# A change to a kernel

A Trainium2 kernel in raw Bass. Each change is traced through the code before it is run; then its result is given, and at the end why.

## The inputs

From the reference program:

~~~python
kernel_name = 'mk_adaln_ffn_d1_seqx_r2_9873a9'
~~~

The reference program's inputs, by name, type and shape:

~~~text
x: float32 [8, 512, 2048]
itok_B_3_7: int32 [8]
L0_cond_A: float32 [8, 2048, 16]
L0_cond_B: float32 [8, 16, 2048]
L0_ffn_weight: float32 [2048, 2048]
L0_ffn_bias: float32 [2048]
L0_ffn_gate_w: float32 [8, 2048]
L0_ffn_in_channel_scale: float32 [8, 2048]
L0_ffn_out_channel_scale: float32 [8, 2048]
~~~

## The kernel

This version passes the check below.

~~~python
from contextlib import ExitStack
import concourse.bass as bass
from concourse import mybir
P = 128
F32 = mybir.dt.float32
F16 = mybir.dt.float16
BF16 = mybir.dt.bfloat16
I32 = mybir.dt.int32
FP8 = mybir.dt.float8e4
ALU = mybir.AluOpType
ACT = mybir.ActivationFunctionType
AX = mybir.AxisListType
def adaln_ffn(nc, x, ids, lora_a, lora_b, weight, bias, gate_w, ics, ocs, out):
    NB, S, H = x.shape
    NA, O, R = lora_a.shape
    E = gate_w.shape[0]
    C = H // P
    T = S // P
    QW = 512
    Q = O // QW
    CQ = C // Q
    RE = R * E
    BW = R + E
    CT = 32
    PARTS = 3
    K2 = PARTS * PARTS * E
    UN = Q * T
    WT = O // P
    HALF = C // 2
    OSB = 4
    NPRE = 3
    XTB = 12
    GQ = 2 * CQ
    G = C // GQ
    assert CQ * CT == P and BW <= CT and XTB == GQ + CQ
    assert RE == P and NA * R == P and H == O and Q * CQ == C and CQ == T == 4 and NB == 8
    x_v = x.rearrange("b (t p) h -> b p t h", p=P)
    out_v = out.rearrange("b (t p) h -> b p t h", p=P)
    a_v = lora_a.rearrange("a (p c) r -> p a (c r)", c=C)
    w_v = weight.rearrange("(w p) h -> w p h", p=P)
    with ExitStack() as ctx:
        def sb(name, shape, dt):
            return ctx.enter_context(nc.sbuf_tensor(name, shape, dt))
        def ps(name, shape, dt):
            return ctx.enter_context(nc.psum_tensor(name, shape, dt))
        def sem(name):
            return ctx.enter_context(nc.semaphore(name))
        wt = sb("sign_w_T", [P, C // 2, O], F16)
        wt8 = wt[:].bitcast(FP8).rearrange("p c (o b) -> p c b o", b=2)
        xb = sb("x_rows", [P, 2, T, H], F32)
        bc = sb("bx_weights", [P, C, NA, R], F32)
        bcur = sb("bx_logit_weights_now", [P, 2, C, CT], F32)
        acol = sb("a_cols", [P, NA, C, R], F32)
        icss = sb("in_scale_scaled", [P, E, C], F32)
        icsb = sb("in_scale_entry", [P, E * C], F32)
        g = sb("g_parts", [P, 2, 2, C, RE], F16)
        gtmp = sb("g_full", [P, 2, CQ, RE], F32)
        m = sb("m_rows", [P, O], F32)
        xT = sb("x_T", [P, XTB, T, P], F32)
        biasb = sb("bias_rows", [P, O], F32)
        oparts = sb("out_scale_stack", [K2, O], BF16)
        pT = sb("p_T", [P, 2, T, P], F32)
        rT = sb("r_T", [K2, 2, T, P], BF16)
        scaled = sb("scaled", [P, OSB, QW], F32)
        sgn = scaled[:].rearrange("p n q -> p (n q)")[:, 0:H // 2].bitcast(FP8).rearrange("p (n h) -> p n h", n=2)
        sgnw = scaled[:].rearrange("p n q -> p (n q)")[:, 0:H // 2].bitcast(F16).rearrange("p (n h) -> p n h", n=2)
        brows = m
        erows = xT[:].rearrange("p c t n -> p (c t n)")[0:2 * E, 0:H]
        ecols = erows.rearrange("e (p c) -> e c p", c=C)
        ident = sb("ident", [P, P], F32)
        ident16 = sb("ident16", [P, P], F16)
        identb = sb("identb", [P, P], BF16)
        rw = sb("b_to_logits", [P, NA, E], F32)
        ga = sb("gate_a", [P, E], F32)
        diag = sb("adapter_diag", [P, NA], F32)
        absmax = sb("absmax", [P, NA + 1], F32)
        rowmax = sb("rowmax", [NA + 1, 2], F32)
        pow2 = sb("pow2", [P, NA + 1], F32)
        upscale = sb("upscale", [P, NA + 1], F32)
        unscale = sb("unscale", [P, NA], F32)
        unow = sb("unscale_now", [P, 2], F32)
        idrow = sb("id_row", [1, NB], I32)
        number = sb("number", [1, NB], I32)
        numberf = sb("number_f", [1, NB], F32)
        idf = sb("id_f", [1, NB], F32)
        key = sb("key", [1, NB], F32)
        pairs = sb("pairs", [1, 3, NB, NB], F32)
        rank = sb("rank", [1, NB], F32)
        sortedf = sb("sorted_f", [1, 2, NB], F32)
        order = sb("order", [1, NB], I32)
        adapter = sb("adapter", [1, NB], I32)
        isnew = sb("is_new", [1, NB], I32)
        mx = sb("logit_max", [P, T], F32)
        sm = sb("exp_sum", [P, T], F32)
        rs = sb("exp_sum_inv", [P, T], F32)
        rt = sb("routing", [P, T, E], F32)
        rparts = sb("routing_parts", [P, T, PARTS, PARTS, E], BF16)
        pn = sb("p_rows", [P, T, R, E], F32)
        ofull = pT[:, 0, 0, :]
        op16 = [pT[:, 0, 1 + i, 0:P // 2].bitcast(BF16) for i in range(PARTS)]
        accs = pn[:].rearrange("p t r e -> p (t r e)")
        fold = sb("tile_fold", [P, BW], F32)
        folds = sb("tile_folds", [P, NA, BW], F32)
        foldnow = sb("tile_fold_now", [P, 2, BW], F32)
        spread = sb("rank_spread", [P, CT], F32)
        psM = ps("ps_m", [P, QW], F32)
        psT = ps("ps_x_T", [P, 2, QW], F32)
        psPre = ps("ps_pre", [P, NPRE, QW], F32)
        psOs = ps("ps_oscale", [P, QW], F32)
        psP = ps("ps_p_T", [P, T, P], F32)
        psA = psP[:].rearrange("p t n -> p (t n)")
        psM2 = [psM[:], psPre[:, NPRE - 1]]
        psB = [*psM2, psT[:, 0], psT[:, 1]]
        acc = psA[:, 0:T * BW].rearrange("p (t w) -> p t w", t=T)
        spare = [psA[:, T * BW + i * T * E:T * BW + (i + 1) * T * E].rearrange("p (t e) -> p t e", t=T) for i in range(3)]
        ex, rtp, rd = spare
        psR = psT[:, 0, 0:QW // 2].bitcast(BF16).rearrange("p (t n) -> p t n", t=T)
        psMax = psPre[:, 1, 0:P]
        psE = psOs[:, 0:C * 2 * E].rearrange("p (c e) -> p c e", c=C)
        psW = [psPre[:, 0].bitcast(F16).rearrange("p (c n) -> p c n", c=HALF),
               psOs[:].bitcast(F16).rearrange("p (c n) -> p c n", c=HALF)]
        ids_in = sem("ids_in")
        number_ok = sem("number_ok")
        sort_step = sem("sort_step")
        order_ok = sem("order_ok")
        gate_in = sem("gate_in")
        ics_in = sem("ics_in")
        etr_done = sem("etr_done")
        ics_ok = sem("ics_ok")
        bias_in = sem("bias_in")
        ocs_in = sem("ocs_in")
        a_in = sem("a_in")
        b_in = sem("b_in")
        w_in = [sem(f"w_in{i}") for i in range(4)]
        x_in = [[sem(f"x_in{i}_{q}") for q in range(Q)] for i in range(2)]
        stored = [[[sem(f"stored{i}_{q}_{h}") for h in range(2)] for q in range(Q)] for i in range(2)]
        osplit = sem("osplit")
        ostack_in = sem("ostack_in")
        ident_ok = sem("ident_ok")
        opart_ok = sem("opart_ok")
        max_ok = sem("max_ok")
        amax_done = sem("amax_done")
        rowpow_ok = sem("rowpow_ok")
        powmm_done = sem("powmm_done")
        bcur_zero = sem("bcur_zero")
        fold_ok = sem("fold_ok")
        gcols_ok = sem("gcols_ok")
        gtiles_done = sem("gtiles_done")
        gtiles_ok = sem("gtiles_ok")
        ga_done = sem("ga_done")
        prep = sem("prep")
        rw_ok = sem("rw_ok")
        scale_ok = sem("scale_ok")
        ics_scaled = sem("ics_scaled")
        icsb_ok = sem("icsb_ok")
        gfold_done = sem("gfold_done")
        spread_ok = sem("spread_ok")
        btr_done = sem("btr_done")
        bt_ok = sem("bt_ok")
        folds_ok = sem("folds_ok")
        sign_ok = sem("sign_ok")
        wtr_done = sem("wtr_done")
        wt_ok = sem("wt_ok")
        bcur_ok = sem("bcur_ok")
        gfull_ok = sem("gfull_ok")
        ghigh_ok = sem("ghigh_ok")
        glow_ok = sem("glow_ok")
        xtr_done = sem("xtr_done")
        xT_ok = sem("xT_ok")
        bx_done = sem("bx_done")
        acc_ok = sem("acc_ok")
        fold_done = sem("fold_done")
        m_done = sem("m_done")
        m_ok = sem("m_ok")
        chain = sem("chain")
        exp_in = sem("exp_in")
        exp_ok = sem("exp_ok")
        rp_ok = sem("rp_ok")
        pr_done = sem("pr_done")
        pT_ok = sem("pT_ok")
        rT_ok = sem("rT_ok")
        pre_done = sem("pre_done")
        os_done = sem("os_done")
        oscale_ok = sem("oscale_ok")
        mul_done = sem("mul_done")
        xbias_ok = sem("xbias_ok")
        out_ok = sem("out_ok")
        pool_out_ok = sem("pool_out_ok")
        block = ctx.enter_context(nc.Block())
        FIRST = {1: 5, 2: 7, 3: 9, 4: 11, 5: 13, 6: 15, 11: 16, 12: 17, 13: 18, 15: 19}
        SECOND = {0: 4, 1: 6, 2: 8, 3: 10, 4: 12, 5: 14}
        assert sorted([*FIRST.values(), *SECOND.values()]) == list(range(CQ, C + CQ))
        GROUP = {3: 0, 7: 1}
        FOLD = 7
        TAKE = FOLD + 1
        PTR = UN - 2
        GSLOT = {8: 0, 9: 1, 12: 2, 14: 3}
        SOFT = {FOLD: ([], ["max"]), FOLD + 1: (["shift"], []), FOLD + 2: (["sum"], ["inverse", "routing"]),
                FOLD + 3: (["rows", "part 0"], ["rest 0", "part 1"]), FOLD + 4: (["rest 1", "part 2"], [])}
        SOFTMAX_OPS = [op for s in sorted(SOFT) for ops in SOFT[s] for op in ops]
        X_LOAD = {2: 0, 4: 1, 6: 2, 8: 3}
        SPLIT = {2: 3, 4: Q, 5: Q + 1, 6: Q + 2, 7: Q + 3}
        POOL_TS = (0, 2)
        def bank(k, s):
            return k.at(UN, s) % NPRE
        M_CHUNKS = {1: range(0, 5), 2: range(5, 10), 3: range(10, C)}
        def dve_tiles(s):
            return sum(i % T not in POOL_TS for i in range(s + 1))
        def pool_tiles(s):
            return s + 1 - dve_tiles(s)
        def os_bank(ahead, s):
            return psM[:] if not ahead and s % 2 else psOs[:]
        def unit(table, s, ahead, ahead2):
            u = table.get(s)
            return None if u is None or not (ahead if u < C else ahead2) else u
        class Step:
            def __init__(self, k):
                self.k, self.par = k, k % 2
            def at(self, per, c):
                return per * self.k + c
            def half(self, per, c):
                return self.k // 2 * per + c
        def entries(body):
            for k in range(NB):
                body(Step(k), k < NB - 1, k < NB - 2)
        @block.sync
        def _(sp):
            def entry(dram, k):
                at = order[0:1, k:k + 1] if isinstance(k, int) else order[0:1, bass.ds(k, 1)]
                b = sp.value_load(at, min_val=0, max_val=NB - 1)
                return dram[bass.ds(b, 1)].rearrange("b p t h -> (b p) t h")
            halves = [slice(0, T // 2), slice(T // 2, T)]
            def store_half(dst, par, q, h, tiles):
                sp.dma_start(dst[:, tiles, q * QW:(q + 1) * QW],
                             xb[:, par, tiles, q * QW:(q + 1) * QW]).then_inc(stored[par][q][h], 16)
            def load_half(src, par, q, h):
                sp.dma_start(xb[:, par, halves[h], q * QW:(q + 1) * QW],
                             src[:, halves[h], q * QW:(q + 1) * QW]).then_inc(x_in[par][q], 16)
            def load_x(src, par, q):
                for h in range(2):
                    load_half(src, par, q, h)
            sp.dma_start(idrow[:], ids.rearrange("(a b) -> a b", a=1)).then_inc(ids_in, 16)
            sp.dma_start(acol[:].rearrange("p a c r -> p a (c r)"), a_v).then_inc(a_in, 16)
            for w in range(WT):
                if w == 1:
                    sp.dma_start(brows[:], lora_b.rearrange("a r i -> (a r) i")).then_inc(b_in, 16)
                if w == 2:
                    sp.wait_ge(order_ok, 3)
                    first = entry(x_v, 0)
                if w in X_LOAD:
                    load_x(first, 0, X_LOAD[w])
                if w == 4:
                    sp.dma_start(ofull, ocs.rearrange("e (j n) -> (e j) n", n=P)).then_inc(ocs_in, 16)
                if w >= 4:
                    sp.wait_ge(sign_ok, w - 3)
                sp.dma_start(xb[:, 1, w % 4, :], w_v[w]).then_inc(w_in[w % 4], 16)
            sp.dma_start(biasb[:], bias.rearrange("(a o) -> a o", a=1).broadcast_to([P, O])).then_inc(bias_in, 16)
            sp.wait_ge(opart_ok, 3)
            for i in range(PARTS):
                for jj in range(PARTS):
                    row = (i * PARTS + jj) * E
                    sp.dma_start(oparts[row:row + E, :].rearrange("e (j n) -> e j n", n=P),
                                 op16[jj]).then_inc(ostack_in, 16)
            sp.wait_ge(sign_ok, WT)
            second = entry(x_v, 1)
            for q in range(Q):
                load_x(second, 1, q)
            def last_block(k, here, q):
                for t in range(T):
                    if q == Q - 1 or t % 2 == 1:
                        sp.wait_ge(out_ok, k.at(UN, OSB + dve_tiles(T * q + t)))
                        sp.wait_ge(pool_out_ok, pool_tiles(T * q + t))
                        store_half(here, k.par, q, t // 2, slice(t, t + 1) if q == Q - 1 else halves[t // 2])
            def refill(k, after, q, h):
                sp.wait_ge(stored[k.par][q][h], k.half(16, 16))
                load_half(after, k.par, q, h)
            def body(k, ahead, ahead2):
                here = entry(out_v, k.at(1, 0))
                after = entry(x_v, k.at(1, 2)) if ahead2 else None
                for q in range(Q):
                    if not ahead:
                        last_block(k, here, q)
                        continue
                    for h in range(2):
                        sp.wait_ge(out_ok, k.at(UN, OSB + T * q + halves[h].stop))
                        store_half(here, k.par, q, h, halves[h])
                        if ahead2 and (q, h) != (0, 0):
                            refill(k, after, *((q, 0) if h else (q - 1, 1)))
                if ahead2:
                    refill(k, after, Q - 1, 1)
            entries(body)
            for par in range(2):
                for q in range(Q):
                    for h in range(2):
                        more = 1 if par == 1 and q == Q - 1 else 0
                        sp.wait_ge(stored[par][q][h], 16 * (NB // 2 + more))
        @block.gpsimd
        def _(pool):
            nc.gpsimd.memset(ident[:], 0.0).then_inc(ident_ok, 1)
            pool.wait_ge(ident_ok, 1)
            nc.gpsimd.affine_select(out=ident[:], in_=ident[:], compare_op=ALU.not_equal, fill=1.0, base=0,
                                    pattern=[[-1, P]], channel_multiplier=1).then_inc(ident_ok, 1)
            pool.wait_ge(ident_ok, 2)
            nc.gpsimd.tensor_copy(ident16[:], ident[:]).then_inc(ident_ok, 1)
            nc.gpsimd.tensor_copy(identb[:], ident[:]).then_inc(ident_ok, 1)
            nc.gpsimd.iota(number[:], pattern=[[1, NB]], base=0, channel_multiplier=0).then_inc(number_ok, 1)
            nc.gpsimd.memset(bcur[:], 0.0).then_inc(bcur_zero, 1)
            for jj in range(CQ):
                sl = slice(jj * CT, jj * CT + BW)
                if jj == 0:
                    nc.gpsimd.tensor_copy(fold[:], ident[:, sl]).then_inc(fold_ok, 1)
                else:
                    pool.wait_ge(fold_ok, jj)
                    nc.gpsimd.tensor_tensor(fold[:], fold[:], ident[:, sl], ALU.add).then_inc(fold_ok, 1)
            pool.wait_ge(fold_ok, CQ)
            nc.gpsimd.tensor_copy(folds[:, :, 0:R], fold[:, 0:R].unsqueeze(1).broadcast_to([P, NA, R])).then_inc(fold_ok, 1)
            def adapter_of(k):
                at = adapter[0:1, k:k + 1] if isinstance(k, int) else adapter[0:1, bass.ds(k, 1)]
                return pool.value_load(at, min_val=0, max_val=NA - 1)
            pool.wait_ge(order_ok, 3)
            a01 = [adapter_of(0), adapter_of(1)]
            pool.wait_ge(scale_ok, 1)
            pool.wait_ge(ics_ok, 1)
            nc.gpsimd.tensor_tensor(icss[:], icss[:], upscale[:, NA:NA + 1].unsqueeze(2).broadcast_to([P, E, C]),
                                    ALU.mult).then_inc(ics_scaled, 1)
            pool.wait_ge(ics_scaled, 1)
            def scale_for(a, count, before):
                if before is not None:
                    pool.wait_ge(gfull_ok, before)
                nc.gpsimd.tensor_tensor(icsb[:], icss[:].rearrange("p e c -> p (e c)"),
                                        upscale[:, bass.ds(a, 1)].broadcast_to([P, E * C]), ALU.mult).then_inc(icsb_ok, 1)
                pool.wait_ge(icsb_ok, count)
            def g_full(a, grp):
                cols = acol[:, bass.ds(a, 1)].rearrange("p a c r -> p (a c) r")[:, grp * CQ:(grp + 1) * CQ, :]
                nc.gpsimd.tensor_tensor(gtmp[:, grp % 2].rearrange("p c (r e) -> p c r e", e=E),
                                        cols.unsqueeze(3).broadcast_to([P, CQ, R, E]),
                                        icsb[:].rearrange("p (e c) -> p c e", e=E)[:, grp * CQ:(grp + 1) * CQ]
                                        .unsqueeze(2).broadcast_to([P, CQ, R, E]), ALU.mult).then_inc(gfull_ok, 1)
            def take_weights(a, par):
                nc.gpsimd.tensor_copy(foldnow[:, par], folds[:, bass.ds(a, 1)].rearrange("p a w -> p (a w)")).then_inc(bcur_ok, 1)
                nc.gpsimd.tensor_copy(bcur[:, par, :, 0:R],
                                      bc[:, :, bass.ds(a, 1), :].rearrange("p c a w -> p c (a w)")).then_inc(bcur_ok, 1)
                nc.gpsimd.tensor_copy(unow[:, par:par + 1], unscale[:, bass.ds(a, 1)]).then_inc(bcur_ok, 1)
            for b in range(2):
                for grp in range(Q):
                    if grp == 0:
                        scale_for(a01[b], b + 1, Q * b if b else None)
                    if 4 * b + grp >= 2:
                        pool.wait_ge(glow_ok, 4 * b + grp - 1)
                    g_full(a01[b], grp)
                    if 4 * b + grp == 2:
                        pool.wait_ge(folds_ok, 1)
                        pool.wait_ge(fold_ok, CQ + 1)
                        take_weights(a01[0], 0)
                    if 4 * b + grp == 3:
                        take_weights(a01[1], 1)
            def add_bias(par, q):
                for t in range(T):
                    xs = xb[:, par, t, q * QW:(q + 1) * QW]
                    nc.gpsimd.tensor_tensor(xs, xs, biasb[:, q * QW:(q + 1) * QW], ALU.add).then_inc(xbias_ok, 1)
            pool.wait_ge(bias_in, 16)
            for q in range(Q):
                pool.wait_ge(xtr_done, CQ * (q + 1))
                add_bias(0, q)
            def body(k, ahead, ahead2):
                if ahead2:
                    a = adapter_of(k.at(1, 2))
                def next_g(grp):
                    if not ahead2:
                        return
                    if grp == 0:
                        pool.wait_ge(glow_ok, 2 * Q)
                        scale_for(a, k.at(1, 3), k.at(Q, 2 * Q))
                    g_full(a, grp)
                def next_low(grp):
                    if not ahead2:
                        return
                    sl = slice(grp * CQ, (grp + 1) * CQ)
                    pool.wait_ge(ghigh_ok, k.at(Q, 2 * Q + grp + 1))
                    nc.gpsimd.tensor_tensor(g[:, k.par, 1, sl, :], gtmp[:, grp % 2], g[:, k.par, 0, sl, :],
                                            ALU.subtract).then_inc(glow_ok, 1)
                    if grp + 2 < Q:
                        pool.wait_ge(glow_ok, k.at(Q, 2 * Q + grp + 1))
                def next_bias(q):
                    if not ahead:
                        return
                    pool.wait_ge(xtr_done, k.at(C, C + CQ * (q + 1)))
                    add_bias(1 - k.par, q)
                next_g(0)
                next_g(1)
                next_bias(0)
                if k.k > 0:
                    next_bias(1)
                    next_bias(2)
                next_low(0)
                next_g(2)
                next_low(1)
                next_g(3)
                if ahead2:
                    pool.wait_ge(oscale_ok, k.at(UN, 2))
                    take_weights(a, k.par)
                next_low(2)
                next_low(3)
                if k.k == 0:
                    next_bias(1)
                    next_bias(2)
                next_bias(3)
                if not ahead:
                    pool.wait_ge(xbias_ok, k.at(UN, UN))
                    for q in range(Q):
                        for t in POOL_TS:
                            s = T * q + t
                            pool.wait_ge(mul_done, k.at(UN, s + OSB + 1))
                            xs = xb[:, k.par, t, q * QW:(q + 1) * QW]
                            nc.gpsimd.tensor_tensor(xs, xs, scaled[:, s % OSB], ALU.add).then_inc(pool_out_ok, 1)
            entries(body)
        @block.scalar
        def _(act):
            def g_high(par, grp):
                nc.scalar.activation(g[:, par, 0, grp * CQ:(grp + 1) * CQ, :], gtmp[:, grp % 2], ACT.Copy).then_inc(ghigh_ok, 1)
            def evac_x(e, u):
                n = C * e + u
                act.wait_ge(xtr_done, n + 1)
                if n >= XTB:
                    act.wait_ge(bx_done, (n - XTB) // GQ + 1)
                nc.scalar.activation(xT[:, n % XTB], psT[:, u % 2, :].rearrange("p (t n) -> p t n", t=T), ACT.Copy).then_inc(xT_ok, 1)
            def evac_m(par, q, src=psM[:]):
                return nc.scalar.activation(m[:, q * QW:(q + 1) * QW], src, ACT.Copy, scale=unow[:, par:par + 1])
            def exps(count):
                act.wait_ge(exp_in, count)
                nc.scalar.activation(ex[:], ex[:], ACT.Exp).then_inc(exp_ok, 1)
            def evac_acc(count):
                act.wait_ge(bx_done, count)
                nc.scalar.activation(accs, psA, ACT.Copy).then_inc(acc_ok, 1)
            def evac_pr(par, count):
                act.wait_ge(pr_done, count)
                nc.scalar.activation(pT[:, par], psP[:], ACT.Copy).then_inc(pT_ok, 1)
                nc.scalar.activation(rT[:, par], psR[0:K2], ACT.Copy).then_inc(rT_ok, 1)
            def sign_w(w):
                act.wait_ge(w_in[w % 4], 16 * (w // 4 + 1))
                if w >= 2:
                    act.wait_ge(wtr_done, w - 1)
                nc.scalar.activation(sgn[:, w % 2, :], xb[:, 1, w % 4, :], ACT.Sign, saturate=False).then_inc(sign_ok, 1)
            def evac_x0(*chunks):
                for u in chunks:
                    evac_x(0, u)
            def first_high(n):
                act.wait_ge(gfull_ok, n + 1)
                g_high(n // Q, n % Q)
            def evac_m0(q):
                act.wait_ge(m_done, q + 1)
                evac_m(0, q, psM2[q % 2]).then_inc(m_ok, 1)
            nc.scalar.dma_start(erows[0:E], gate_w).then_inc(gate_in, 16)
            nc.scalar.dma_start(erows[E:2 * E], ics).then_inc(ics_in, 16)
            act.wait_ge(etr_done, 1)
            nc.scalar.activation(icss[:].rearrange("p e c -> p c e"), psE[:, :, E:2 * E], ACT.Copy).then_inc(ics_ok, 1)
            act.wait_ge(bcur_zero, 1)
            nc.scalar.activation(bcur[:, 0, :, 0:E], psE[:, :, 0:E], ACT.Copy).then_inc(gcols_ok, 1)
            def is_new(k):
                return act.value_load(isnew[0:1, k:k + 1], min_val=0, max_val=1)
            act.wait_ge(order_ok, 3)
            news = {k: is_new(k) for k in range(1, NB // 2 + 1)}
            sign_w(0)
            news.update({k: is_new(k) for k in range(NB // 2 + 1, NB)})
            first_high(0)
            sign_w(1)
            first_high(1)
            first_high(2)
            sign_w(2)
            evac_x0(0, 1)
            sign_w(3)
            first_high(3)
            evac_x0(2, 3, 4, 5)
            sign_w(4)
            evac_x0(6, 7)
            sign_w(5)
            first_high(4)
            first_high(5)
            evac_x0(8, 9)
            sign_w(6)
            evac_x0(10, 11)
            act.wait_ge(btr_done, Q)
            act.wait_ge(bcur_ok, 6)
            evac_m0(0)
            sign_w(7)
            first_high(6)
            first_high(7)
            evac_x0(12, 13, 14, 15)
            sign_w(8)
            sign_w(9)
            evac_acc(G)
            sign_w(10)
            exps(1)
            evac_m0(1)
            sign_w(11)
            sign_w(12)
            sign_w(13)
            sign_w(14)
            evac_m0(2)
            sign_w(15)
            act.wait_ge(ostack_in, 16 * K2 // E)
            evac_pr(0, 1)
            evac_m0(Q - 1)
            for u in range(CQ):
                evac_x(1, u)
            nc.scalar.activation(scaled[0:1, 0, 0:1], ident[0:1, 0:1], ACT.Copy).then_inc(oscale_ok, 1)
            def body(k, ahead, ahead2):
                new = news[k.k + 1] if ahead else None
                for s in range(UN):
                    q, t = divmod(s, T)
                    if ahead and s == FOLD:
                        evac_acc(k.at(G, 2 * G))
                    u = unit(FIRST, s, ahead, ahead2)
                    if u is not None:
                        evac_x(k.k + 1, u)
                    if ahead and s == PTR:
                        evac_pr(1 - k.par, k.at(1, 2))
                    act.wait_ge(os_done, k.at(UN, s + 1))
                    if not ahead and s >= OSB and t in POOL_TS:
                        act.wait_ge(pool_out_ok, pool_tiles(s - OSB))
                    else:
                        act.wait_ge(mul_done, k.at(UN, s + 1))
                    nc.scalar.activation(scaled[:, s % OSB, :], os_bank(ahead, s), ACT.Copy).then_inc(oscale_ok, 1)
                    if ahead and q >= 1 and t == 0:
                        with act.If(new == 1):
                            evac_m(1 - k.par, q - 1)
                    if ahead and s == FOLD + 2:
                        exps(k.at(1, 2))
                    u = unit(SECOND, s, ahead, ahead2)
                    if u is not None:
                        evac_x(k.k + 1, u)
                    if ahead2 and s - 1 in GSLOT:
                        grp = GSLOT[s - 1]
                        act.wait_ge(gfull_ok, k.at(Q, 2 * Q + grp + 1))
                        g_high(k.par, grp)
                    if ahead and s == UN - 1:
                        with act.If(new == 1):
                            act.wait_ge(pre_done, k.at(UN, s + 1))
                            evac_m(1 - k.par, Q - 1)
            entries(body)
        @block.vector
        def _(dve):
            V = nc.vector
            def sort_entries():
                steps_done = [0]
                def link(i):
                    steps_done[0] += 1
                    i.then_inc(sort_step, 1)
                    dve.wait_ge(sort_step, steps_done[0])
                def along(a):
                    return a.unsqueeze(1).broadcast_to([1, NB, NB])
                def across(a):
                    return a.unsqueeze(2).broadcast_to([1, NB, NB])
                dve.wait_ge(number_ok, 1)
                dve.wait_ge(ids_in, 16)
                V.tensor_copy(idf[:], idrow[:])
                link(V.tensor_copy(numberf[:], number[:]))
                link(V.scalar_tensor_tensor(out=key[:], in0=idf[:], scalar=float(NB), in1=numberf[:],
                                            op0=ALU.mult, op1=ALU.add))
                link(V.tensor_tensor(pairs[:, 0], along(key[:]), across(key[:]), ALU.is_lt))
                link(V.tensor_reduce(rank[:], pairs[:, 0], AX.X, ALU.add))
                link(V.tensor_tensor(pairs[:, 0], along(rank[:]), across(numberf[:]), ALU.is_equal))
                V.tensor_tensor(pairs[:, 1], pairs[:, 0], along(numberf[:]), ALU.mult)
                link(V.tensor_tensor(pairs[:, 2], pairs[:, 0], along(idf[:]), ALU.mult))
                link(V.tensor_reduce(sortedf[:], pairs[:, 1:3], AX.X, ALU.add))
                V.tensor_copy(order[:], sortedf[:, 0]).then_inc(order_ok, 1)
                V.tensor_copy(adapter[:], sortedf[:, 1]).then_inc(order_ok, 1)
                V.tensor_tensor(isnew[:, 1:NB], sortedf[:, 1, 1:NB], sortedf[:, 1, 0:NB - 1],
                                ALU.not_equal).then_inc(order_ok, 1)
            def split_oscale():
                dve.wait_ge(ocs_in, 16)
                V.tensor_copy(op16[0], ofull).then_inc(opart_ok, 1)
                dve.wait_ge(opart_ok, 1)
                V.tensor_tensor(ofull, ofull, op16[0], ALU.subtract).then_inc(osplit, 1)
                dve.wait_ge(osplit, 1)
                V.tensor_copy(op16[1], ofull).then_inc(opart_ok, 1)
                dve.wait_ge(opart_ok, 2)
                V.tensor_tensor(op16[2], ofull, op16[1], ALU.subtract).then_inc(opart_ok, 1)
            def evac_w(w):
                dve.wait_ge(wtr_done, w + 1)
                V.tensor_copy(wt[:, :, w * P:(w + 1) * P], psW[w % 2]).then_inc(wt_ok, 1)
            def g_low(par, grp, count):
                dve.wait_ge(ghigh_ok, count)
                sl = slice(grp * CQ, (grp + 1) * CQ)
                V.tensor_tensor(g[:, par, 1, sl, :], gtmp[:, grp % 2], g[:, par, 0, sl, :], ALU.subtract).then_inc(glow_ok, 1)
            sort_entries()
            dve.wait_ge(ident_ok, 4)
            V.memset(spread[:, R:CT], 0.0).then_inc(spread_ok, 1)
            V.tensor_reduce(spread[:, 0:R], ident[:].rearrange("p (a r) -> p r a", r=R), AX.X, ALU.add).then_inc(spread_ok, 1)
            V.tensor_reduce(diag[:], ident[:].rearrange("p (a r) -> p a r", r=R), AX.X, ALU.add).then_inc(prep, 1)
            dve.wait_ge(a_in, 16)
            V.tensor_reduce(absmax[:, 0:NA], acol[:].rearrange("p a c r -> p a (c r)"), AX.X, ALU.max,
                            apply_absolute_value=True).then_inc(max_ok, 1)
            dve.wait_ge(ics_ok, 1)
            V.tensor_reduce(absmax[:, NA:NA + 1], icss[:].rearrange("p e c -> p (e c)"), AX.X, ALU.max,
                            apply_absolute_value=True).then_inc(max_ok, 1)
            dve.wait_ge(amax_done, 1)
            V.tensor_reduce(rowmax[:, 0:1], psMax[0:NA + 1, :], AX.X, ALU.max).then_inc(prep, 1)
            dve.wait_ge(prep, 2)
            V.tensor_scalar(rowmax[:, 0:1], rowmax[:, 0:1], 2.0 ** -100, None, ALU.max).then_inc(prep, 1)
            dve.wait_ge(prep, 3)
            V.tensor_scalar(rowmax[:, 1:2].bitcast(I32), rowmax[:, 0:1].bitcast(I32), 0x7F800000, None,
                            ALU.bitwise_and).then_inc(rowpow_ok, 1)
            dve.wait_ge(powmm_done, 1)
            V.tensor_copy(pow2[:], psMax[:, 0:NA + 1]).then_inc(prep, 1)
            dve.wait_ge(prep, 4)
            V.reciprocal(upscale[:], pow2[:]).then_inc(prep, 1)
            V.tensor_scalar(unscale[:], pow2[:, 0:NA], pow2[:, NA:NA + 1], 2.0 ** -13, ALU.mult, ALU.mult).then_inc(prep, 1)
            dve.wait_ge(prep, 5)
            V.tensor_scalar(upscale[:, 0:NA], upscale[:, 0:NA], 2.0 ** 7, None, ALU.mult).then_inc(prep, 1)
            V.tensor_scalar(upscale[:, NA:NA + 1], upscale[:, NA:NA + 1], 2.0 ** 6, None, ALU.mult).then_inc(scale_ok, 1)
            evac_w(0)
            dve.wait_ge(gtiles_done, 1)
            V.tensor_copy(accs[:, 0:P], psA[:, 0:P]).then_inc(gtiles_ok, 1)
            def evac_bt(n):
                dve.wait_ge(btr_done, n + 1)
                V.tensor_copy(bc[:, n * CQ:(n + 1) * CQ, :, :],
                              psB[n].rearrange("p (c a r) -> p c a r", c=CQ, a=NA)).then_inc(bt_ok, 1)
            evac_bt(0)
            evac_bt(1)
            dve.wait_ge(ga_done, 1)
            V.tensor_copy(ga[:], psP[:, 0, 0:E]).then_inc(prep, 1)
            dve.wait_ge(prep, 8)
            V.tensor_tensor(rw[:], ga[:].unsqueeze(1).broadcast_to([P, NA, E]),
                            diag[:].unsqueeze(2).broadcast_to([P, NA, E]), ALU.mult).then_inc(rw_ok, 1)
            g_low(0, 0, 1)
            evac_bt(2)
            evac_bt(3)
            evac_w(1)
            g_low(0, 1, 2)
            dve.wait_ge(gfold_done, 1)
            V.tensor_copy(folds[:, :, R:BW], psA[:, 0:NA * E].rearrange("p (a e) -> p a e", a=NA)).then_inc(folds_ok, 1)
            g_low(0, 2, 3)
            CH = 9
            def softmax(b, op):
                def after(c):
                    dve.wait_ge(chain, b(CH, c))
                logits, bx = acc[:, :, R:BW], acc[:, :, 0:R]
                def parts(i, src):
                    return V.tensor_copy(rparts[:, :, i], src[:].unsqueeze(2).broadcast_to([P, T, PARTS, E]))
                if op == "max":
                    dve.wait_ge(fold_done, b(1, 1))
                    V.tensor_reduce(mx[:], logits, AX.X, ALU.max).then_inc(chain, 1)
                if op == "shift":
                    after(1)
                    V.tensor_tensor(ex[:], logits, mx[:].unsqueeze(2).broadcast_to([P, T, E]),
                                    ALU.subtract).then_inc(exp_in, 1)
                if op == "sum":
                    dve.wait_ge(exp_ok, b(1, 1))
                    V.tensor_reduce(sm[:], ex[:], AX.X, ALU.add).then_inc(chain, 1)
                if op == "inverse":
                    after(2)
                    V.reciprocal(rs[:], sm[:]).then_inc(chain, 1)
                if op == "routing":
                    after(3)
                    V.tensor_tensor(rt[:], ex[:], rs[:].unsqueeze(2).broadcast_to([P, T, E]), ALU.mult).then_inc(chain, 1)
                    V.tensor_tensor(rtp[:], ex[:], rs[:].unsqueeze(2).broadcast_to([P, T, E]), ALU.mult).then_inc(chain, 1)
                if op == "rows":
                    after(4)
                    V.tensor_tensor(pn[:], bx.unsqueeze(3).broadcast_to([P, T, R, E]),
                                    rt[:].unsqueeze(2).broadcast_to([P, T, R, E]), ALU.mult).then_inc(rp_ok, 1)
                if op == "part 0":
                    after(5)
                    parts(0, rtp).then_inc(chain, 1)
                if op == "rest 0":
                    after(6)
                    V.tensor_tensor(rd[:], rtp[:], rparts[:, :, 0, 0, :], ALU.subtract).then_inc(chain, 1)
                if op == "part 1":
                    after(7)
                    parts(1, rd).then_inc(chain, 1)
                if op == "rest 1":
                    after(8)
                    V.tensor_tensor(rd[:], rd[:], rparts[:, :, 1, 0, :], ALU.subtract).then_inc(chain, 1)
                if op == "part 2":
                    after(9)
                    parts(2, rd).then_inc(rp_ok, 1)
            fixed = lambda per, c: c
            for w in range(2, WT):
                evac_w(w)
                if w == 6:
                    split_oscale()
                if w in SPLIT:
                    n = SPLIT[w]
                    g_low(n // Q, n % Q, n + 1)
                if w == 9:
                    for op in SOFTMAX_OPS:
                        softmax(fixed, op)
            def body(k, ahead, ahead2):
                nxt = lambda per, c: k.at(per, per + c)
                def add_tile(s):
                    q, t = divmod(s, T)
                    if not ahead and t in POOL_TS:
                        return
                    dve.wait_ge(mul_done, k.at(UN, s + OSB + 1))
                    dve.wait_ge(xbias_ok, k.at(UN, s + 1))
                    xs = xb[:, k.par, t, q * QW:(q + 1) * QW]
                    V.tensor_tensor(xs, psPre[:, bank(k, s)], xs, ALU.add).then_inc(out_ok, 1)
                for s in range(UN):
                    q, t = divmod(s, T)
                    first, second = SOFT.get(s, ([], [])) if ahead else ([], [])
                    dve.wait_ge(pre_done, k.at(UN, s + 1))
                    dve.wait_ge(oscale_ok, k.at(UN, s + 2))
                    pre, by = psPre[:, bank(k, s)], scaled[:, s % OSB]
                    to = by if not ahead and t in POOL_TS else pre
                    V.tensor_tensor(to, pre, by, ALU.mult).then_inc(mul_done, 1)
                    for op in first:
                        softmax(nxt, op)
                    add_tile(s)
                    for op in second:
                        softmax(nxt, op)
            V.memset(mx[:, 0:1], 0.0).then_inc(out_ok, OSB)
            V.memset(mx[:, 1:2], 0.0).then_inc(mul_done, OSB)
            entries(body)
        @block.tensor
        def _(pe):
            mm = nc.tensor.matmul
            def transpose_x(u, par, loaded, free):
                if loaded is not None:
                    pe.wait_ge(x_in[par][u // CQ], 2 * loaded)
                if free is not None:
                    pe.wait_ge(xT_ok, free)
                for t in range(T):
                    i = nc.tensor.transpose(psT[:, u % 2, t * P:(t + 1) * P], xb[:, par, t, u * P:(u + 1) * P],
                                            ident[:])
                i.then_inc(xtr_done, 1)
            def product_x(e, grp):
                pe.wait_ge(xT_ok, C * e + GQ * (grp + 1))
                for c in range(GQ * grp, GQ * (grp + 1)):
                    jj = c % CQ
                    i = mm(psA[jj * CT:(jj + 1) * CT, :], bcur[:, e % 2, c, :],
                           xT[:, (C * e + c) % XTB].rearrange("p t n -> p (t n)"), start=(c < CQ), stop=(c >= C - CQ))
                i.then_inc(bx_done, 1)
            def fold_tiles(ready, par):
                pe.wait_ge(acc_ok, ready)
                for t in range(T):
                    i = mm(acc[:, t, :], accs[:, t * P:(t + 1) * P], foldnow[:, par], start=True, stop=True)
                i.then_inc(fold_done, 1)
            def product_m(q, chunks, par, to=psM[:], cols=slice(0, QW)):
                sl = slice(q * QW + cols.start, q * QW + cols.stop)
                for c in chunks:
                    for part in range(2):
                        i = mm(to[:, cols], g[:, par, part, c, :], wt8[:, c // 2, c % 2, sl],
                               start=(c == 0 and part == 0), stop=(c == C - 1 and part == 1))
                return i
            def transpose_pr(ready, free):
                pe.wait_ge(rp_ok, ready)
                if free is not None:
                    pe.wait_ge(xT_ok, free)
                for t in range(T):
                    nc.tensor.transpose(psP[:, t, :], pn[:, t].rearrange("p r e -> p (r e)"), ident[:])
                for t in range(T):
                    i = nc.tensor.transpose(psR[0:K2, t, :], rparts[:, t].rearrange("p i j e -> p (i j e)"), identb[:])
                i.then_inc(pr_done, 1)
            def transpose_w(w):
                pe.wait_ge(sign_ok, w + 1)
                if w >= 2:
                    pe.wait_ge(wt_ok, w - 1)
                for c in range(HALF):
                    i = nc.tensor.transpose(psW[w % 2][:, c, :], sgnw[:, w % 2, c:H // 2:HALF], ident16[:])
                i.then_inc(wtr_done, 1)
            news = {}
            def take_new(*entries):
                for k in entries:
                    news[k] = pe.value_load(isnew[0:1, k:k + 1], min_val=0, max_val=1)
            pe.wait_ge(ident_ok, 4)
            pe.wait_ge(gate_in, 16)
            pe.wait_ge(ics_in, 16)
            for c in range(C):
                i = nc.tensor.transpose(psE[:, c, :], ecols[:, c, :], ident[0:2 * E, 0:2 * E])
            i.then_inc(etr_done, 1)
            pe.wait_ge(order_ok, 3)
            take_new(1, 2)
            pe.wait_ge(gcols_ok, 1)
            pe.wait_ge(a_in, 16)
            for c in range(C):
                jj = c % CQ
                i = mm(psA[jj * CT:(jj + 1) * CT, 0:P].rearrange("p (a r) -> p a r", a=NA), bcur[:, 0, c, :],
                       acol[:, :, c, :], start=(c < CQ), stop=(c >= C - CQ))
            i.then_inc(gtiles_done, 1)
            take_new(3)
            pe.wait_ge(max_ok, 2)
            mm(psMax[0:NA + 1, :], absmax[:], ident[:], start=True, stop=True).then_inc(amax_done, 1)
            take_new(4)
            pe.wait_ge(rowpow_ok, 1)
            mm(psMax[:, 0:NA + 1], rowmax[:, 1:2].broadcast_to([NA + 1, P]), ident[0:NA + 1, 0:NA + 1],
               start=True, stop=True).then_inc(powmm_done, 1)
            take_new(5)
            transpose_w(0)
            pe.wait_ge(b_in, 16)
            for c in range(C):
                i = nc.tensor.transpose(psB[c // CQ][:, (c % CQ) * P:(c % CQ + 1) * P], brows[:, c * P:(c + 1) * P],
                                        ident[:])
                if c % CQ == CQ - 1:
                    i.then_inc(btr_done, 1)
            pe.wait_ge(gtiles_ok, 1)
            pe.wait_ge(fold_ok, CQ)
            mm(psA[:, 0:E], accs[:, 0:P], fold[:, 0:E], start=True, stop=True).then_inc(ga_done, 1)
            take_new(6)
            transpose_w(1)
            pe.wait_ge(rw_ok, 1)
            pe.wait_ge(spread_ok, 2)
            for jj in range(CQ):
                i = mm(psA[jj * CT:(jj + 1) * CT, 0:NA * E], spread[:], rw[:].rearrange("p a e -> p (a e)"),
                       start=True, stop=True)
            i.then_inc(gfold_done, 1)
            take_new(7)
            def transpose_x0(*chunks):
                for u in chunks:
                    transpose_x(u, 0, 16 if u % CQ == 0 else None, u - 1 if u >= 2 else None)
            def transpose_x1(*chunks):
                for u in chunks:
                    transpose_x(u, 1, 16 if u == 0 else None, C + u - 1)
            def first_m(n, *parts):
                q, h = divmod(n, 2)
                for t in parts:
                    if t == 0:
                        pe.wait_ge(wt_ok, 2 * (n + 1))
                        if n == 0:
                            pe.wait_ge(bt_ok, 2)
                        if h == 0 and q >= 2:
                            pe.wait_ge(m_ok, q - 1)
                    if n == 0:
                        pe.wait_ge(glow_ok, t + 1)
                    i = product_m(q, range(t * CQ, (t + 1) * CQ), 0, psM2[q % 2], slice(h * QW // 2, (h + 1) * QW // 2))
                    if h == 1 and t == T - 1:
                        i.then_inc(m_done, 1)
            pe.wait_ge(bt_ok, Q)
            transpose_x0(0, 1)
            first_m(0, 0, 1)
            transpose_w(2)
            transpose_x0(2, 3)
            first_m(0, 2)
            transpose_w(3)
            transpose_x0(4, 5)
            first_m(0, 3)
            transpose_x0(6, 7)
            first_m(1, 0)
            transpose_w(4)
            first_m(1, 1)
            pe.wait_ge(bcur_ok, 3)
            product_x(0, 0)
            transpose_w(5)
            transpose_x0(8, 9)
            first_m(1, 2)
            transpose_x0(10, 11)
            first_m(1, 3)
            first_m(2, 0)
            transpose_w(6)
            first_m(2, 1, 2, 3)
            transpose_w(7)
            transpose_x0(12, 13, 14, 15)
            first_m(3, 0)
            product_x(0, 1)
            transpose_w(8)
            first_m(3, 1, 2)
            transpose_w(9)
            fold_tiles(1, 0)
            first_m(3, 3)
            transpose_w(10)
            first_m(4, 0, 1, 2)
            transpose_w(11)
            transpose_pr(2, C)
            first_m(4, 3)
            transpose_w(12)
            first_m(5, 0, 1, 2)
            transpose_w(13)
            first_m(5, 3)
            first_m(6, 0)
            transpose_w(14)
            first_m(6, 1, 2)
            transpose_w(15)
            first_m(6, 3)
            first_m(7, 0, 1, 2, 3)
            pe.wait_ge(rT_ok, 1)
            transpose_x1(0, 1, 2, 3)
            pe.wait_ge(ostack_in, 16 * K2 // E)
            def body(k, ahead, ahead2):
                def wait_pre(s):
                    u = s - NPRE
                    if ahead or u < 0:
                        pe.wait_ge(out_ok, k.at(UN, OSB + u + 1))
                    elif u % T in POOL_TS:
                        pe.wait_ge(mul_done, k.at(UN, OSB + u + 1))
                    else:
                        pe.wait_ge(out_ok, k.at(UN, OSB + dve_tiles(u)))
                def slots(new):
                    for s in range(UN):
                        q, t = divmod(s, T)
                        sl = slice(q * QW, (q + 1) * QW)
                        def transpose(table):
                            u = unit(table, s, ahead, ahead2)
                            if u is None:
                                return
                            if u < C:
                                loaded = k.half(16, 16 + 16 * k.par) if u % CQ == 0 else None
                                transpose_x(u, 1 - k.par, loaded, k.at(C, C + u - 1))
                            else:
                                loaded = k.half(16, 32) if u == C else None
                                transpose_x(u - C, k.par, loaded, k.at(C, C + u - 1))
                        if ahead and s in GROUP:
                            if GROUP[s] == 0:
                                pe.wait_ge(bcur_ok, k.at(3, 6))
                            product_x(k.k + 1, GROUP[s])
                        transpose(FIRST)
                        if ahead and s == PTR:
                            transpose_pr(k.at(2, 4), k.at(C, 2 * C + CQ - 1) if ahead2 else None)
                        if ahead and s == UN - 1:
                            with pe.If(new == 1):
                                product_m(q, M_CHUNKS[t], 1 - k.par)
                        if k.k == 0 and t == 0:
                            pe.wait_ge(m_ok, q + 1)
                        if s == 0:
                            pe.wait_ge(pT_ok, k.at(1, 1))
                            pe.wait_ge(rT_ok, k.at(1, 1))
                        pe.wait_ge(oscale_ok, k.at(UN, s + 1 if ahead or s < 2 else s))
                        mm(os_bank(ahead, s), rT[:, k.par, t, :], oparts[:, sl], start=True, stop=True).then_inc(os_done, 1)
                        wait_pre(s)
                        mm(psPre[:, bank(k, s)], pT[:, k.par, t, :], m[:, sl], start=True, stop=True).then_inc(pre_done, 1)
                        transpose(SECOND)
                        if ahead and t >= 1 and s < UN - 1:
                            if s == 1:
                                pe.wait_ge(glow_ok, k.at(Q, 2 * Q))
                            if t == 1:
                                pe.wait_ge(oscale_ok, k.at(UN, s + 2))
                            with pe.If(new == 1):
                                product_m(q, M_CHUNKS[t], 1 - k.par)
                        if ahead and s == FOLD:
                            fold_tiles(k.at(1, 2), 1 - k.par)
                slots(news[k.k + 1] if ahead else None)
            entries(body)
_INS = ['x', 'itok_B_3_7', 'L0_cond_A', 'L0_cond_B', 'L0_ffn_weight', 'L0_ffn_bias', 'L0_ffn_gate_w',
        'L0_ffn_in_channel_scale', 'L0_ffn_out_channel_scale']
def kernel(**inputs):
    import numpy as _np
    import concourse.bacc as _bacc
    from concourse import mybir as _mybir
    from concourse.bass_utils import run_bass_kernel_spmd as _run
    nc = _bacc.Bacc("TRN2", target_bir_lowering=False, num_devices=1, dynamic_dma_scratch_size=1024)
    arrays, args = {}, []
    for name in _INS:
        a = _np.ascontiguousarray(inputs[name])
        arrays[f"in_{name}_dram"] = a
        args.append(nc.dram_tensor(f"in_{name}_dram", a.shape, _mybir.dt.from_np(a.dtype), kind="ExternalInput").ap())
    shape = inputs['x'].shape
    args.append(nc.dram_tensor("out_0_dram", shape, _mybir.dt.float32, kind="ExternalOutput").ap())
    adaln_ffn(nc, *args)
    r = _run(nc, [arrays], core_ids=[0])
    return r.results[0]["out_0_dram"]
~~~

## The check

Each version is built for the chip and then run in the instruction-level simulator with its race detector on. The run must end, and the outputs must be finite and agree with the reference within bounds. A version can fail by a data race, a semaphore race, a deadlock, NaN or inf, wrong values, a read of memory that it has not written, or a refusal by the build. The simulator fills memory that was never written with NaN and refuses most reads of bytes that still belong to an earlier tile. The race detector takes semaphore waits and drains, with what follows from them, as order. Queue order serves between TensorE's matmuls and transposes, except in the row-tile case below; on another engine it does not order a compute instruction's write after an earlier compute instruction's read, whatever the distance. It also counts as data races, when nothing orders them, two engines on one PSUM bank and 32-partition quadrant, reads included; two matmuls from different row tiles of one tiling mode into one bank and quadrant; and two Pool instructions in which different Q7 cores both read or both write the same 16 partitions, the cores being counted from each operand's start partition. A wait on an engine's compute instruction covers its earlier compute instructions. Most reads of SBUF or PSUM bytes last written under another tensor's name are refused, padding included.

## Change 1, to the kernel above

~~~diff
--- before.py
+++ after.py
@@ -176,6 +176,8 @@
         exp_in = sem("exp_in")
         exp_ok = sem("exp_ok")
         rp_ok = sem("rp_ok")
+        part_ok = sem("part_ok")
+        rest_ok = sem("rest_ok")
         pr_done = sem("pr_done")
         pT_ok = sem("pT_ok")
         rT_ok = sem("rT_ok")
@@ -196,7 +198,8 @@
         PTR = UN - 2
         GSLOT = {8: 0, 9: 1, 12: 2, 14: 3}
         SOFT = {FOLD: ([], ["max"]), FOLD + 1: (["shift"], []), FOLD + 2: (["sum"], ["inverse", "routing"]),
-                FOLD + 3: (["rows", "part 0"], ["rest 0", "part 1"]), FOLD + 4: (["rest 1", "part 2"], [])}
+                FOLD + 3: (["rows"], []), FOLD + 4: ([], ["rest 0"]), FOLD + 5: ([], ["rest 1"])}
+        PART = {FOLD + 4: 0, FOLD + 5: 1, FOLD + 6: 2}
         SOFTMAX_OPS = [op for s in sorted(SOFT) for ops in SOFT[s] for op in ops]
         X_LOAD = {2: 0, 4: 1, 6: 2, 8: 3}
         SPLIT = {2: 3, 4: Q, 5: Q + 1, 6: Q + 2, 7: Q + 3}
@@ -429,6 +432,14 @@
             def exps(count):
                 act.wait_ge(exp_in, count)
                 nc.scalar.activation(ex[:], ex[:], ACT.Exp).then_inc(exp_ok, 1)
+            def part(i, per_entry):
+                if i == 0:
+                    act.wait_ge(chain, per_entry(5, 5))
+                    act.wait_ge(rp_ok, per_entry(2, 1))
+                else:
+                    act.wait_ge(rest_ok, per_entry(2, i))
+                nc.scalar.activation(rparts[:, :, i], (rtp if i == 0 else rd)[:].unsqueeze(2).broadcast_to([P, T, PARTS, E]),
+                                     ACT.Copy).then_inc(part_ok if i < 2 else rp_ok, 1)
             def evac_acc(count):
                 act.wait_ge(bx_done, count)
                 nc.scalar.activation(accs, psA, ACT.Copy).then_inc(acc_ok, 1)
@@ -492,7 +503,10 @@
             sign_w(10)
             exps(1)
             evac_m0(1)
+            part(0, lambda per, c: c)
             sign_w(11)
+            part(1, lambda per, c: c)
+            part(2, lambda per, c: c)
             sign_w(12)
             sign_w(13)
             sign_w(14)
@@ -526,6 +540,8 @@
                             evac_m(1 - k.par, q - 1)
                     if ahead and s == FOLD + 2:
                         exps(k.at(1, 2))
+                    if ahead and s in PART:
+                        part(PART[s], lambda per, c: k.at(per, per + c))
                     u = unit(SECOND, s, ahead, ahead2)
                     if u is not None:
                         evac_x(k.k + 1, u)
@@ -631,13 +647,11 @@
             dve.wait_ge(gfold_done, 1)
             V.tensor_copy(folds[:, :, R:BW], psA[:, 0:NA * E].rearrange("p (a e) -> p a e", a=NA)).then_inc(folds_ok, 1)
             g_low(0, 2, 3)
-            CH = 9
+            CH = 5
             def softmax(b, op):
                 def after(c):
                     dve.wait_ge(chain, b(CH, c))
                 logits, bx = acc[:, :, R:BW], acc[:, :, 0:R]
-                def parts(i, src):
-                    return V.tensor_copy(rparts[:, :, i], src[:].unsqueeze(2).broadcast_to([P, T, PARTS, E]))
                 if op == "max":
                     dve.wait_ge(fold_done, b(1, 1))
                     V.tensor_reduce(mx[:], logits, AX.X, ALU.max).then_inc(chain, 1)
@@ -659,21 +673,13 @@
                     after(4)
                     V.tensor_tensor(pn[:], bx.unsqueeze(3).broadcast_to([P, T, R, E]),
                                     rt[:].unsqueeze(2).broadcast_to([P, T, R, E]), ALU.mult).then_inc(rp_ok, 1)
-                if op == "part 0":
+                if op == "rest 0":
+                    dve.wait_ge(part_ok, b(2, 1))
                     after(5)
-                    parts(0, rtp).then_inc(chain, 1)
-                if op == "rest 0":
-                    after(6)
-                    V.tensor_tensor(rd[:], rtp[:], rparts[:, :, 0, 0, :], ALU.subtract).then_inc(chain, 1)
-                if op == "part 1":
-                    after(7)
-                    parts(1, rd).then_inc(chain, 1)
+                    V.tensor_tensor(rd[:], rtp[:], rparts[:, :, 0, 0, :], ALU.subtract).then_inc(rest_ok, 1)
                 if op == "rest 1":
-                    after(8)
-                    V.tensor_tensor(rd[:], rd[:], rparts[:, :, 1, 0, :], ALU.subtract).then_inc(chain, 1)
-                if op == "part 2":
-                    after(9)
-                    parts(2, rd).then_inc(rp_ok, 1)
+                    dve.wait_ge(part_ok, b(2, 2))
+                    V.tensor_tensor(rd[:], rd[:], rparts[:, :, 1, 0, :], ALU.subtract).then_inc(rest_ok, 1)
             fixed = lambda per, c: c
             for w in range(2, WT):
                 evac_w(w)
~~~

### Trace

1. The diff, hunk by hunk.
 - Two semaphores are added: `part_ok` and `rest_ok`.
 - `SOFT` with FOLD = 7 becomes: slot 10 first "rows", slot 11 second "rest 0", slot 12 second "rest 1". `PART` = {11: 0, 12: 1, 13: 2}.
 - A ScalarE function `part(i, per_entry)` writes `rparts[:, :, i]` (SBUF, bf16) from `rtp` or `rd` (both in the bank of `psP`).
 - The ScalarE prologue gains part 0 after `evac_m0(1)`, and parts 1 and 2 after `sign_w(11)`.
 - The ScalarE body calls `part` after the `exps` place, before the SECOND evacuation.
 - `CH` goes from 9 to 5, and the VectorE `parts` helper is gone.
 - The three VectorE "part" ops are gone. "rest 0" and "rest 1" wait on `part_ok` and increment `rest_ok`; "part 2" now raises `rp_ok` from ScalarE.

2. Counts on `chain`. The remaining increments per entry are max 1, sum 2, inverse 3, routing 4 and 5. That is 5, equal to `CH`. `after(c)` asks for c in the prologue and 5k+5+c in the body. Part 0 asks for `per_entry(5, 5)`: 5 in the prologue, 10 at k = 0, 40 at k = 6. Eight entries of 5 give 40, so the last wait is met exactly.

3. Counts on the new semaphores. Parts 0 and 1 raise `part_ok`, two per entry; "rest 0" waits 2k+3 and "rest 1" 2k+4 in the body, 1 and 2 in the prologue. The two rest ops raise `rest_ok`, and part i waits `per_entry(2, i)`, the same numbers. Each has one incrementing engine, so these waits name the right instruction.

4. `rp_ok` now has two incrementing engines. Could part 0's wait for 2e+1 be met by the wrong increment? Entry e's odd value comes from "rows" on VectorE, its even value from part 2. Part 2 follows part 0's wait on "rows" in ScalarE's queue. Next-entry "rows" sits behind `fold_done`, which PE raises only after the earlier `transpose_pr`, which waited `pe.wait_ge(rp_ok, ready)` for the even value. The increments strictly alternate, so no wait can be met by another one.

5. Prologue, for deadlock. VectorE at w = 9 runs the whole softmax and now stops at "rest 0" until part 0. ScalarE reaches part 0 after `sign_w(10)`, `exps(1)` and `evac_m0(1)`. The last needs `m_done` 2, raised by `first_m(3, 3)`. Does PE need anything from the stopped VectorE for that? `first_m(3, 0)` needs `wt_ok` 8, while `evac_w(9)` has already given 10. `transpose_w(9)` needs `sign_ok` 10, given before `evac_acc(G)`. `fold_tiles(1, 0)` needs `acc_ok` 1. Hence `m_done` 2 arrives, part 0 runs, and "rest 0" follows.

6. Prologue continued. `sign_w(11)` needs `wtr_done` 10, from `transpose_w(9)`, which precedes `fold_tiles`. Its load needs `sign_ok` 8. Part 1 waits "rest 0", "rest 1" waits part 1, part 2 waits "rest 1". PE may run `transpose_w(10)` (`sign_ok` 11, `wt_ok` 9), then `first_m(4, ...)` (`wt_ok` 10, `m_ok` 1) and `transpose_w(11)` (`sign_ok` 12, `wt_ok` 10), before `transpose_pr(2, C)` waits for part 2. None of these needs VectorE's w = 10.

7. Body, middle trip. ScalarE slot 11 emits `oscale_ok` before part 0, which then waits for "rows" in VectorE slot 10. That needs PE slot 10 and `oscale_ok` of slot 10, both earlier. VectorE holds at the end of slot 11 for part 0. ScalarE slot 12 needs `os_done` of slot 12 and `mul_done` of slot 8; PE's os matmul there needs `oscale_ok` of slot 11 only, and the preceding u = 17 transpose needs an earlier `xT_ok`. Part 1 at 12 waits "rest 0" at 11; "rest 1" at 12 waits part 1; part 2 at 13 waits "rest 1".

8. Slots 13 and 14. PE slot 13's `product_m` at t = 1 waits `oscale_ok` s+2, which ScalarE emits before part 2. PE's `transpose_pr` at slot 14 waits `rp_ok`, given in ScalarE slot 13 ahead of the slot 14 `evac_pr`. The `g_high` at slot 13 stands after part 2, and part 2 needs nothing that Pool does only after that `g_high`. The graph always runs backward in slot number or between distinct halves of one slot, so it is acyclic. At k = 7 `ahead` is false and neither side runs these ops.

9. PSUM collisions. The Trainium skill's PSUM page says two engines on one bank and quadrant collide, reads included. `rtp`, `rd`, `ex` and `acc` share the bank of `psP`. Does "rows", reading `bx`, overlap part 0? `act.wait_ge(rp_ok, per_entry(2, 1))` closes that. VectorE's next access there is "rest 0", after part 0's `part_ok`; then "rest 1", after part 1. Part 2 follows `rest_ok` 2. Between these, VectorE's multiply and add touch `psPre`, and `evac_w` comes only after the softmax. PE's later `psP` writers, `transpose_pr` and the next entry's `product_x` and `fold_tiles`, come behind `rp_ok`; PE meanwhile uses `psM`, `psPre`, `psOs`, `psT`.

10. Removed waits, same-engine hazards. `after(8)` formerly protected the in-place `rd`. "rest 1" reads what "rest 0" wrote: rest 0 → `rest_ok` → part 1 → `part_ok` 2 → rest 1, a transitive order that also covers part 1's read of `rd` before the overwrite. "rest 0" keeps `after(5)` for `rtp`. Its own read of `rtp` comes before the next entry's routing through `rest_ok`, part 2, `rp_ok`, PE and `fold_done`. `rs` is read by the routing pair, and "rest 0" waits for chain 5, so the next reciprocal is ordered as well.

11. Overwriting `rparts` in the next entry. The readers are PE's `psR` transposes and the two rest ops. ScalarE passed `act.wait_ge(pr_done, count)` in `evac_pr` before the next part 0, and `rest_ok` values cover VectorE's reads. First reads of `rparts[:, :, 0, 0]` and `[:, :, 1, 0]` are behind `part_ok`, and all three planes are written before the transpose.

12. Operands. RE = 128, BW ≤ 32 and K2 = 9E ≤ 128 fit R = 16, E = 8. The input is `[128, 4, 3, 8]` fp32 in PSUM with a zero-step dimension, the output bf16 in SBUF: partition plus three free dimensions. ScalarE may read PSUM, and no narrow PSUM write is involved. Rounding to bf16 is followed by an exact remainder against the stored value, so the three-part sum holds however the copy rounds.

13. Weighing. No fault was found. The riskiest new access is ScalarE's read of `rtp` in the bank that VectorE reads for "rows"; `act.wait_ge(rp_ok, per_entry(2, 1))` closes it. The next riskiest, `rd` rewritten in place, is closed by `dve.wait_ge(part_ok, b(2, 2))`. The forecast is that the version will pass.

Verdict before the run: it passes the check (chance of passing: 93 in 100).

### Result

The version passed the check.

## Why change 1 passed

A near version failed with a data race:

~~~text
PsumBankConflict: PSUM bank conflict (core 0): Activation READ(ps_p_T) and the earlier DVE READ(ps_p_T) both use PSUM bank 7, partitions 0-31, and nothing orders them: the earlier instruction is DVE instruction #62 and engine Activation is only synchronized with DVE instructions through #61.
Prior Instruction I-3120 : DVE TensorTensor wait:S[chain]>=4 out=[dt.float32@p_rows_set:[[512, 128], [1, 512]]] in=[dt.float32@ps_p_T_set:[[512, 128], [24, 4], [1, 16], [0, 8]], dt.float32@routing_set:[[32, 128], [8, 4], [0, 16], [1, 8]]] op=AluOpType.mult  update:S[rp_ok]++1
[cut]
~~~

From that version to this one:

~~~diff
--- before.py
+++ after.py
@@ -436,4 +436,5 @@
                 if i == 0:
                     act.wait_ge(chain, per_entry(5, 5))
+                    act.wait_ge(rp_ok, per_entry(2, 1))
                 else:
                     act.wait_ge(rest_ok, per_entry(2, i))
~~~

The weakest place is ScalarE's new read of `rtp` in part 0. `rtp` lives in the bank of `psP`, and VectorE's "rows" reads `bx` from that same bank.

`act.wait_ge(chain, per_entry(5, 5))` proves only that the routing pair is done. "rows" follows the pair and raises `rp_ok`, not `chain`, so it could still be reading. The near version differs only by lacking `act.wait_ge(rp_ok, per_entry(2, 1))`. Its message names the DVE TensorTensor with `wait:S[chain]>=4` and `update:S[rp_ok]++1`, which is "rows". That is instruction #62, while Activation is synchronized only through #61, likely the second routing multiply. The Activation read is likely part 0, since the message is cut there.

The added wait covers #62. Later accesses alternate: "rest 0" waits `part_ok` 1, part 1 waits `rest_ok` 1, "rest 1" waits `part_ok` 2, part 2 waits `rest_ok` 2.

The deciding rule is in the check and the message: two engines on one bank and quadrant conflict even when both read. The Trainium skill's PSUM page agrees and measured ScalarE-read against VectorE-read raising the error on trn2. The near version on a chip: not run.

The trace in hindsight. The forecast was right. Step 9 decided it: it asked whether "rows" overlaps part 0 and closed that with the `rp_ok` wait, the exact line the near version lacks. Step 4 showed that this wait cannot be met by part 2's increment, because the values alternate. Recounted: 5 `chain` increments per entry, 40 over eight entries; part 0's wait 10 at k = 0 and 40 at k = 6; `part_ok` waits 2k+3 and 2k+4. The pass also settles the deadlock questions of steps 5 to 8 and the ScalarE operand of step 12, for the simulator only.

To carry over. When work on a PSUM operand moves to another engine, look for every access to that bank by the old engine, reads of other columns included, and check that the new wait counts the last of them rather than only the producer of the data.
